# A change to a kernel

A Trainium2 kernel in raw Bass. Each change is traced through the code before it is run; then its result is given, and at the end why.

## The inputs

From the reference program:

~~~python
kernel_name = 'mk_decoder_postln_d4_seqx_r8_3918d8'
~~~

The reference program's inputs, by name, type and shape:

~~~text
x: float32 [8, 128, 256]
ctx_2048: float32 [8, 128, 256]
mask_BxS2_bk0: bool [8, 128]
L0_attn_w_qkv: float32 [3072, 256]
L0_attn_w_proj: float32 [256, 2048]
L0_xattn_Wq: float32 [512, 256]
L0_xattn_Wk: float32 [256, 64]
L0_xattn_Wv: float32 [256, 64]
L0_xattn_Wsk: float32 [256, 64]
L0_xattn_Wsv: float32 [256, 64]
L0_xattn_Wo: float32 [256, 256]
L0_ffn_weight: float32 [256, 256]
L0_ffn_lora_A: float32 [8, 16, 256]
L0_ffn_lora_B: float32 [8, 256, 16]
L0_ffn_router_w: float32 [8, 256]
L1_attn_Wq: float32 [256, 2048]
L1_attn_Wk: float32 [256, 2048]
L1_attn_Wv: float32 [256, 2048]
L1_attn_Wo: float32 [2048, 256]
L1_attn_lambda_init: float32 [16]
L1_xattn_gamma: float32 []
L1_ffn_gate_w: float32 [32, 256]
L1_ffn_Wg: float32 [32, 256, 96]
L1_ffn_Wu: float32 [32, 256, 96]
L1_ffn_Wd: float32 [32, 96, 256]
L1_ffn_cWg: float32 [16, 256, 128]
L1_ffn_cWu: float32 [16, 256, 128]
L1_ffn_cWd: float32 [16, 128, 256]
L2_attn_Wq: float32 [256, 256]
L2_attn_bq: float32 [256]
L2_attn_Wk: float32 [256, 256]
L2_attn_bk: float32 [256]
L2_attn_Wv: float32 [256, 256]
L2_attn_bv: float32 [256]
L2_attn_Wo: float32 [256, 256]
L2_attn_bo: float32 [256]
L2_xattn_w: float32 [256]
L2_xattn_u: float32 [256]
L2_ffn_Wg: float32 [16, 256]
L2_ffn_W1: float32 [16, 176, 256]
L2_ffn_W2: float32 [16, 256, 176]
L2_ffn_W3: float32 [16, 176, 256]
L2_ffn_W1s: float32 [352, 256]
L2_ffn_W2s: float32 [256, 352]
L2_ffn_W3s: float32 [352, 256]
L3_attn_in_proj_w: float32 [256, 1024]
L3_attn_conv_w: float32 [512, 1, 4]
L3_attn_conv_b: float32 [512]
L3_attn_x_proj_w: float32 [512, 160]
L3_attn_dt_proj_w: float32 [128, 512]
L3_attn_dt_proj_b: float32 [512]
L3_attn_out_proj_w: float32 [512, 256]
L3_attn_A_log: float32 [512, 16]
L3_attn_D_param: float32 [512]
L3_ffn_gate_w: float32 [8, 256]
L3_ffn_w1: float32 [8, 128, 256]
L3_ffn_w2: float32 [8, 256, 128]
L3_ffn_w3: float32 [8, 128, 256]
L3_ffn_sw1: float32 [128, 256]
L3_ffn_sw2: float32 [256, 128]
L3_ffn_sw3: float32 [128, 256]
~~~

## The kernel

This version passes the check below. Parts that the changes do not touch are left out, as marked.

~~~python
from collections import namedtuple
from contextlib import ExitStack
import numpy as np
import concourse.bass as bass
from concourse import mybir
F32 = mybir.dt.float32
F32R = mybir.dt.float32r
BF16 = mybir.dt.bfloat16
U16 = mybir.dt.uint16
U8 = mybir.dt.uint8
ALU = mybir.AluOpType
ACT = mybir.ActivationFunctionType
# ... lines 13 to 25 left out
CF = {}
CFN = 0
for _n, _w in (("id", 128), ("bm16", 8), ("cos", 128), ("sin", 128), ("lowq", 1), ("lowk", 1)):
    CF[_n] = (CFN, CFN + _w)
# ... lines 30 to 38 left out
def constants():
# ... lines 40 to 46 stand in the diff
    ang = (np.arange(1, 129, dtype=np.float32)[None, :] * theta[:, None].astype(np.float32)).astype(np.float32)
    cf[:, CF["cos"][0]:CF["cos"][1]] = np.cos(ang)
    cf[:, CF["sin"][0]:CF["sin"][1]] = np.sin(ang) * np.where(d < 8, -1.0, 1.0)[:, None]
# ... lines 50 to 62 left out
        for src, k0, n, col in segs:
# ... lines 64 to 91 left out
    def __init__(self, sem, base):
        self.sem, self.base = sem, base
    def at(self, n):
        return self.sem, (self.base + n if n > 0 else 0)
class Engine:
    def __init__(self, e, sem):
        self.e, self.sem, self.n, self.seen = e, sem, 0, {}
    def wait_ge(self, sem, value):
        if value > self.seen.get(sem, 0):
            self.seen[sem] = value
            self.e.wait_ge(sem, value)
    def up(self):
        self.n += 1
        return 1
    def settle(self):
        self.wait_ge(self.sem, self.n)
    def mm(self, o, l, r, start, stop):
        return self.e.matmul(o, l, r, start=start, stop=stop, skip_group_check=True)
    def act(self, o, i, f, bias=0.0, scale=1.0):
        return self.e.activation(o, i, f, bias=bias, scale=scale)
    def tt(self, o, a, b, op):
        return self.e.tensor_tensor(o, a, b, op)
    def ts(self, o, a, s1, op0, s2=None, op1=None):
        if op1 is None:
            return self.e.tensor_scalar(o, a, s1, None, op0)
        return self.e.tensor_scalar(o, a, s1, s2, op0, op1)
    def st3(self, o, a, s, b, op0, op1):
        return self.e.scalar_tensor_tensor(out=o, in0=a, scalar=s, in1=b, op0=op0, op1=op1)
    def red(self, o, i, op, negate=None):
        return self.e.tensor_reduce(o, i, AX, op, negate=negate)
    def scan(self, o, a, b, initial, op0, op1):
        return self.e.tensor_tensor_scan(o, a, b, initial, op0, op1)
def build(nc, A, out):
    with ExitStack() as ctx:
# ... lines 126 to 129 left out
        X = sb("X", [128, 8, 256])
        Y = sb("Y", [128, 8, 256])
        XT = sb("XT", [128, 2, 1024])
        CX = sb("CX", [128, 8, 256])
        CT = sb("CT", [128, 2, 1024])
        sm = sb("sm", [128, SMN])
        cf = sb("cf", [128, CFN])
        cb = sb("cb", [128, CBN], BF16)
        CR = sb("CR", [128, NSEL * 128], BF16)
        stt = sb("stt", [128, 8, 6])
        mv = sb("mv", [128, 8, 2])
        rs = sb("rs", [128, 8])
        half = sb("half", [128, 8])
# ... lines 143 to 151 left out
        banks = [ctx.enter_context(nc.psum_tensor(f"ps{i}", [128, 512], F32))[:, :] for i in range(8)]
        class Room:
            def __init__(self, *regions):
                self.left = [[t, 0, size] for t, size in regions]
            def take(self, n, dt=F32):
                w = n if dt != BF16 else (n + 1) // 2
                for r in self.left:
                    if r[1] + w <= r[2]:
                        a = r[0][:, r[1]:r[1] + w]
                        r[1] += w
                        return a.bitcast(dt) if dt == BF16 else a
                raise ValueError("no room")
            def ring(self, k, n):
                return [self.take(n) for _ in range(k)]
        def plain():
            return Room((AR0, 11312), (AR1, 12288))
        sems = {}
        sent = {}
        def stage(**counts):
            made = {}
            for name, n in counts.items():
                if name not in sems:
                    sems[name], sent[name] = sem("s_" + name), 0
                made[name] = Signal(sems[name], sent[name])
                sent[name] += n
            return namedtuple("Stage", made)(**made)
        s_own = {n: sem("s_own_" + n) for n in ("pe", "dve", "act", "pool", "sp")}
        s_x, s_c, s_n, s_y, s_al, s_sel, s_m, s_out = (sem("s_" + n) for n in ("x", "c", "n", "y", "al", "sel", "m", "out"))
# ... lines 180 to 187 left out
        def smc(n):
            return sm[:, SM[n][0]:SM[n][1]]
# ... lines 190 to 197 left out
        def tp(e, o, i):
            n = i.shape[0]
            return e.e.transpose(o, i, ident[0:n, 0:n])
# ... lines 201 to 206 left out
        def tok(b):
            return slice(128 * b, 128 * (b + 1))
# ... lines 209 to 214 left out
        def chunk(k):
# ... lines 216 to 261 stand in the diff
                self.hi = hi.rearrange("p (c n) -> p c n", c=2)
                self.lo = lo.rearrange("p (c n) -> p c n", c=2)
            def act(self, e):
                need_room(e, self.l)
                for b in range(8):
                    need_xt(e, self.l, b)
                    e.e.copy(self.hi[:, :, tok(b)], XT[:, :, tok(b)]).then_inc(self.T.xh.sem, 1)
# ... lines 269 to 274 left out
        def dve_soft(e, bank, E, m, n, w, done):
            s3 = bank[:, 0:n * w].rearrange("p (n w) -> p n w", n=n)
            e3 = E[:, 0:n * w].rearrange("p (n w) -> p n w", n=n)
            e.red(m[:, 0:n], s3, ALU.max).then_inc(e.sem, e.up())
            e.settle()
            e.tt(e3, s3, m[:, 0:n].unsqueeze(2).broadcast_to([128, n, w]), ALU.subtract).then_inc(done.sem, 1)
        def pe_turn(e, E, T, n=4):
# ... lines 282 to 284 left out
        class GroupedAttention:
            def __init__(self, l):
# ... lines 287 to 298 left out
                self.T = T = stage(xh=8, xs=8, wh=12, wl=12, worked=112, taken_a=24, taken_d=80, scored=32, softed=32,
                                   exped=32, rowed=32, scaled=32, turned=32, copied=32, valued=32, gathered=32)
# ... lines 301 to 306 left out
                self.place = {job: n for n, job in enumerate(order)}
# ... lines 308 to 314 stand in the diff
                    else:
                        d += 1
                        self.emptied[job] = T.taken_d.at(d)
# ... lines 318 to 552 left out
        class WindowAttention:
# ... lines 554 to 586 left out
            def pe(self, e):
# ... lines 588 to 619 left out
                for i in range(77):
                    B, t8 = divmod(i, 8)
                    if 0 <= i - 5 < 64:
                        j = i - 5
                        b, g = divmod(j, 8)
                        O = banks[(5, 1)[j // 4 % 2]]
# ... lines 626 to 638 left out
                    if i < 64:
# ... lines 640 to 650 left out
                        t.then_inc(T.scored.sem, 1)
# ... lines 652 to 658 stand in the diff
                            e.wait_ge(*T.vcopied.at(b + 3 if b + 3 <= 8 else 8))
                        e.wait_ge(*T.divided.at(2 * b + hf if hf else 0))
                        e.wait_ge(*T.lifted.at(2 * b + hf + 1))
# ... lines 662 to 821 left out
            def pool(self, e):
                T = self.T
# ... lines 824 to 830 stand in the diff
# ... lines 831 to 866 left out
        class DifferenceAttention:
            def __init__(self, l):
# ... lines 869 to 880 left out
                self.T = T = stage(xh=8, xs=8, wh=24, wl=24, worked=160, taken_a=64, taken_d=88, scored=64, softed=64,
                                   exped=64, rowed=64, scaled=64, joined=64, turned=64, copied=64, valued=64, gathered=64, lam=1)
# ... lines 883 to 888 left out
# ... lines 889 to 895 stand in the diff
# ... lines 896 to 975 left out
            def pe(self, e):
# ... lines 977 to 979 left out
                for i in range(70):
                    if i >= 6:
                        self.pe_job(e, ("o", i - 6))
                    if 0 <= i - 5 < 64:
# ... lines 984 to 989 left out
                        O = banks[4 + (2 * j + 1) % 3]
# ... lines 991 to 1135 left out
        class Routing:
            def __init__(self, l, room, E, k):
                self.l, self.E, self.k = l, E, k
                def three_d(n):
                    return room.take(8 * n).rearrange("p (b e) -> p b e", b=8)
                self.lg, self.pad, self.mk, self.ex = three_d(E), three_d(E + 8), three_d(E), three_d(E)
                self.top, self.cut = three_d(8), three_d(8)
                self.m, self.s, self.s2 = room.take(8), room.take(8), room.take(8)
            def pe(self, e, wr, done):
                E = self.E
# ... lines 1146 to 1152 left out
            def dve_logits(self, e, made):
                E = self.E
# ... lines 1155 to 1191 left out
        class Lora:
# ... lines 1193 to 1203 left out
            def pe(self, e):
# ... lines 1205 to 1207 left out
                for i in range(11):
                    b = i - 2
                    if 0 <= b < 8:
                        e.wait_ge(*T.weighted.at(b + 1))
                        e.wait_ge(*T.copied.at(b))
# ... lines 1213 to 1219 stand in the diff
                        e.mm(k, self.at[b % 2], self.wl, False, True).then_inc(T.wout.sem, 1)
# ... lines 1221 to 1264 left out
        class ColumnAttention:
# ... lines 1266 to 1275 left out
            def pe(self, e):
                T, l = self.T, self.l
                need_room(e, l)
                for i in range(71):
                    if 0 <= i - 4 < 64:
# ... lines 1281 to 1283 left out
                        O, P = banks[5 + b % 2], self.P[j % 3]
# ... lines 1285 to 1299 left out
                    if i < 64:
# ... lines 1301 to 1303 left out
                        e.wait_ge(*T.keyed.at(b + 1))
                        e.wait_ge(*T.softed.at(i - 2))
                        e.mm(banks[i % 3], X[:, b, tok(qc)], self.KB[b % 2][:, four(hp)], True, True).then_inc(T.scored.sem, 1)
# ... lines 1307 to 1313 stand in the diff
                        pe_turn_state(e, l, i // 8 - 1)
            def dve(self, e):
                T, l = self.T, self.l
                need_room(e, l)
                for i in range(71):
                    b = i // 8 - 1
                    if i % 8 == 4 and i >= 12:
                        o3 = banks[5 + b % 2][:, 0:272].rearrange("p (n e) -> p n e", e=17)
                        rc, ox = self.rc[b % 2], self.ox[b % 2]
# ... lines 1323 to 1339 left out
            def act(self, e):
# ... lines 1341 to 1344 left out
                for i in range(71):
                    if 0 <= i - 2 < 64:
                        j = i - 2
                        e.wait_ge(*T.turned.at(j + 1))
                        e.wait_ge(*T.valued.at(j - 2))
# ... lines 1350 to 1356 stand in the diff
                T, l = self.T, self.l
                need_room(e, l)
                e.e.memset(self.v4[:, :, :, 16:17], 1.0).then_inc(T.ones.sem, 1)
# ... lines 1360 to 1363 left out
                         cfc("bm16").unsqueeze(2).broadcast_to([128, 8, 256]), ALU.mult).then_inc(T.keyed.sem, 1)
# ... lines 1365 to 1553 left out
            def __init__(self, l):
                super().__init__(l, 40, 48, False)
                self.R = Routing(l, self.room, 32, 4)
                self.clamped = self.room.take(256).rearrange("p (b e) -> p b e", b=8)
                self.router = smc("r1")
# ... lines 1559 to 1581 left out
            def act(self, e):
                self.X.act(e)
                for u in range(3):
                    self.act_split(e, u)
                self.R.act_exp(e, self.T.lessmax, self.T.lexped)
                self.act_run(e)
        class SharedAndFourExperts(Experts):
            def __init__(self, l):
                super().__init__(l, 25, 17, False)
                self.R = Routing(l, self.room, 16, 4)
                self.router = smc("r2")
# ... lines 1593 to 1607 left out
            def act(self, e):
                self.X.act(e)
                for u in range(3):
                    self.act_split(e, u)
                self.R.act_exp(e, self.T.lessmax, self.T.lexped)
                self.act_run(e)
        class SharedAndTwoExperts(Experts):
            def __init__(self, l):
                super().__init__(l, 9, 9, True)
                self.R = Routing(l, self.room, 8, 2)
                self.clamped = self.room.take(64).rearrange("p (b e) -> p b e", b=8)
                self.router = smc("r3")
# ... lines 1620 to 1637 left out
            def act(self, e):
# ... lines 1639 to 1643 left out
                e.act(self.R.ex, self.R.lg, ACT.Exp, scale=-1.0).then_inc(T.lexped.sem, 1)
# ... lines 1645 to 1653 stand in the diff
                self.k3 = room.take(2048).rearrange("p (c n) -> p c n", c=2)
                self.v4 = room.take(8 * 16 * 17).rearrange("p (b h e) -> p b h e", b=8, h=16)
                self.tmp, self.KB = room.ring(4, 512), room.ring(4, 1024)
# ... lines 1657 to 1663 stand in the diff
                return 12 * n + 4 * x + 2 * c2 + rot
            def pe(self, e):
# ... lines 1666 to 1668 left out
                for n in range(2):
# ... lines 1670 to 1679 left out
                    for b in range(4 * n, 4 * n + 4):
                        m = 12 * n + 8 + b % 4
                        e.wait_ge(*T.taken.at(m - 1))
# ... lines 1683 to 1689 stand in the diff
                        e.wait_ge(*T.copied.at(j + 1))
                        e.wait_ge(*T.taken.at(12 * (b // 4) + 8 + b % 4 + 1))
# ... lines 1692 to 1698 left out
                    if 0 <= i - 3 < 32:
# ... lines 1700 to 1702 left out
                        pe_turn(e, self.E[j % 4], banks[(4, 6)[j % 2]]).then_inc(T.turned.sem, 1)
                    if i < 32:
# ... lines 1705 to 1711 stand in the diff
                             True).then_inc(T.scored.sem, 1)
# ... lines 1713 to 1731 stand in the diff
                for n in range(2):
# ... lines 1733 to 1744 left out
                    e.wait_ge(*T.ones.at(1))
                    for b in range(4 * n, 4 * n + 4):
                        m = 12 * n + 8 + b % 4
# ... lines 1748 to 1754 stand in the diff
                        rc = self.rc[b % 2]
                        e.wait_ge(*T.valued.at(4 * b + 4))
                        e.e.reciprocal(rc, o3[:, :, 16]).then_inc(e.sem, e.up())
                        e.settle()
# ... lines 1759 to 1793 stand in the diff
                e.e.memset(self.v4[:, :, :, 16:17], 1.0).then_inc(T.ones.sem, 1)
# ... lines 1795 to 1800 left out
                def keys(m):
                    b, c = divmod(m, 2)
                    e.wait_ge(*T.roped.at(4 * (b // 4) + 4))
                    e.wait_ge(*T.scored.at(2 * m - 6))
                    e.tt(self.KB[m % 4].rearrange("p (h n) -> p h n", h=8),
                         self.k3[:, c, tok(b)].unsqueeze(1).broadcast_to([128, 8, 128]),
# ... lines 1807 to 1928 stand in the diff
                room = plain()
# ... lines 1930 to 2038 left out
            def pe(self, e):
# ... lines 2040 to 2086 left out
                for i in range(130):
# ... lines 2088 to 2091 left out
                    if i % 4 == 1 and i < 124:
# ... lines 2093 to 2099 stand in the diff
            def dve_conv(self, e, q):
                T = self.T
                n, c = divmod(q, 4)
# ... lines 2103 to 2109 stand in the diff
                    t = e.st3(uc, h3[:, :, i:i + 128], self.cw[:, c, i:i + 1], uc, ALU.mult, ALU.add)
# ... lines 2111 to 2199 left out
            def act_silu_sum(self, e, n, k):
# ... lines 2201 to 2207 stand in the diff
                e.wait_ge(*T.gate.at(4 + c + 1))
# ... lines 2209 to 2386 left out
        class MemoryAttention:
            def __init__(self, l):
                self.l = l
                room = plain()
                self.m8 = room.take(1024, BF16).bitcast(U8)[:, 0:1024]
                self.MF, self.MN, self.any = room.take(1024), room.take(1024), room.take(8)
                self.E, self.P = room.ring(2, 512), room.ring(2, 512)
                self.m, self.r = room.ring(2, 4), room.ring(2, 4)
                self.T = stage(scored=2, softed=2, exped=2, turned=2, copied=2, valued=8)
            def pe(self, e):
# ... lines 2397 to 2399 left out
                for n in range(2):
# ... lines 2401 to 2406 left out
                    e.wait_ge(*T.exped.at(n + 1))
                    pe_turn(e, self.E[n], banks[4 + n]).then_inc(T.turned.sem, 1)
                    for b in range(4):
# ... lines 2410 to 2416 stand in the diff
                for b in (6, 7):
                    pe_turn_state(e, l, b)
# ... lines 2419 to 2452 left out
            def act(self, e):
# ... lines 2454 to 2461 left out
                for b in (6, 7):
                    act_copy_state(e, l, b)
# ... lines 2464 to 2471 stand in the diff
            starts.append(starts[-1] + 128 * n)
        with nc.Block() as block:
            @block.sync
            def _(raw):
# ... lines 2476 to 2506 left out
                for k in range(first_chunk[10], len(sizes)):
# ... lines 2508 to 2514 stand in the diff
            def _(raw):
# ... lines 2516 to 2519 left out
            def _(raw):
# ... lines 2521 to 2539 left out
    I = {k: np.asarray(v) for k, v in inputs.items()}
# ... lines 2541 to 2580 left out
        def up(a, s):
            z = np.zeros((3200, 256), np.float32)
            z[0:2816] = a.reshape(2816, 256)
            z[2816:3168] = s
            return z
# ... lines 2586 to 2615 left out
    cf, cb, al, sel = constants()
# ... lines 2617 to 2639 left out
~~~

## The check

Each version is built for the chip and then run in the instruction-level simulator with its race detector on. The run must end, and the outputs must be finite and agree with the reference within bounds. A version can fail by a data race, a semaphore race, a deadlock, NaN or inf, wrong values, a read of memory that it has not written, or a refusal by the build. The simulator fills memory that was never written with NaN and refuses most reads of bytes that still belong to an earlier tile.

## Change 1, to the kernel above

~~~diff
--- before.py
+++ after.py
@@ -40,7 +40,7 @@
     p = np.arange(128)
     cf = np.zeros((128, CFN), np.float32)
     cf[:, CF["id"][0]:CF["id"][1]] = np.eye(128)
-    cf[:, CF["bm16"][0]:CF["bm16"][1]] = (p[:, None] // 16 == np.arange(8)[None, :])
+    cf[:, CF["bm16"][0]:CF["bm16"][1]] = 0.25 * (p[:, None] // 16 == np.arange(8)[None, :])
     d = p % 16
     j = (d % 8).astype(np.float32)
     theta = np.float32(10000.0) ** (np.float32(-2.0) * j / np.float32(16))
@@ -216,46 +216,60 @@
             return W[:, k % 3, 0:sizes[k]]
         def loaded(k):
             return s_w[k % 3], 16 * (k // 3 + 1)
-        N = stage(added=96, aggr=96, rstd=96, normed=96, xturned=88, xt=88)
+        Ends = namedtuple("Ends", "added aggr rstd normed xturned xt")
+        N = {}
+        for _l in range(12):
+            if _l == 7:
+                N[_l] = Ends(*stage(added7=8, aggr7=8, rstd7=8, normed7=8, xturned7=8, xt7=8))
+            else:
+                N[_l] = Ends(*stage(added=8, aggr=8, rstd=8, normed=8, xturned=8, xt=8))
         def need_xt(e, l, b):
             if l == 0:
                 e.wait_ge(s_x, 16)
             else:
-                e.wait_ge(*N.xt.at(8 * (l - 1) + b + 1))
+                e.wait_ge(*N[l - 1].xt.at(b + 1))
         def need_x(e, l, b):
             if l == 0:
                 e.wait_ge(s_n, 16)
             else:
-                e.wait_ge(*N.normed.at(8 * (l - 1) + b + 1))
+                e.wait_ge(*N[l - 1].normed.at(b + 1))
         def need_room(e, l):
-            e.wait_ge(*N.added.at(8 * l))
+            if l > 0:
+                e.wait_ge(*N[l - 1].added.at(8))
         def dve_add(e, l, b, src, base=None, scalar=None):
             y = Y[:, b, :]
             need_x(e, l, b)
             if scalar is None:
-                e.tt(y, src, X[:, b, :] if base is None else base, ALU.add).then_inc(N.added.sem, 1)
+                e.tt(y, src, X[:, b, :] if base is None else base, ALU.add).then_inc(N[l].added.sem, 1)
             else:
-                e.st3(y, src, scalar, X[:, b, :], ALU.mult, ALU.add).then_inc(N.added.sem, 1)
-            e.wait_ge(*N.added.at(8 * l + b + 1))
+                e.st3(y, src, scalar, X[:, b, :], ALU.mult, ALU.add).then_inc(N[l].added.sem, 1)
+            e.wait_ge(*N[l].added.at(b + 1))
             e.e.bn_stats(stt[:, b, :], y).then_inc(e.sem, e.up())
             e.settle()
-            e.e.bn_aggr(mv[:, b, :], stt[:, b, :]).then_inc(N.aggr.sem, 1)
+            e.e.bn_aggr(mv[:, b, :], stt[:, b, :]).then_inc(N[l].aggr.sem, 1)
         def pool_rstd(e, l, b):
-            e.wait_ge(*N.aggr.at(8 * l + b + 1))
+            e.wait_ge(*N[l].aggr.at(b + 1))
             e.ts(rs[:, b:b + 1], mv[:, b, 1:2], 1e-5, ALU.add).then_inc(e.sem, e.up())
             e.settle()
-            e.tt(rs[:, b:b + 1], rs[:, b:b + 1], half[:, b:b + 1], ALU.pow).then_inc(N.rstd.sem, 1)
+            e.tt(rs[:, b:b + 1], rs[:, b:b + 1], half[:, b:b + 1], ALU.pow).then_inc(N[l].rstd.sem, 1)
         def dve_norm(e, l, b):
-            e.wait_ge(*N.rstd.at(8 * l + b + 1))
-            e.ts(X[:, b, :], Y[:, b, :], mv[:, b, 0:1], ALU.subtract, rs[:, b:b + 1], ALU.mult).then_inc(N.normed.sem, 1)
+            e.wait_ge(*N[l].rstd.at(b + 1))
+            e.ts(X[:, b, :], Y[:, b, :], mv[:, b, 0:1], ALU.subtract, rs[:, b:b + 1], ALU.mult).then_inc(N[l].normed.sem, 1)
+        def state_bank(l):
+            return banks[1 if l == 7 else 7][:, 0:256]
+        def need_state_bank(e, l, b):
+            if b:
+                e.wait_ge(*N[l].xt.at(b))
+            elif l > 0 and l != 7:
+                e.wait_ge(*N[l - 1].xt.at(8))
         def pe_turn_state(e, l, b):
-            e.wait_ge(*N.normed.at(8 * l + b + 1))
-            e.wait_ge(*N.xt.at(8 * l + b))
-            tp(e, banks[7][:, 0:128], X[:, b, 0:128])
-            tp(e, banks[7][:, 128:256], X[:, b, 128:256]).then_inc(N.xturned.sem, 1)
+            e.wait_ge(*N[l].normed.at(b + 1))
+            need_state_bank(e, l, b)
+            tp(e, state_bank(l)[:, 0:128], X[:, b, 0:128])
+            tp(e, state_bank(l)[:, 128:256], X[:, b, 128:256]).then_inc(N[l].xturned.sem, 1)
         def act_copy_state(e, l, b):
-            e.wait_ge(*N.xturned.at(8 * l + b + 1))
-            e.e.copy(XT[:, :, tok(b)], banks[7][:, 0:256].rearrange("p (c n) -> p c n", c=2)).then_inc(N.xt.sem, 1)
+            e.wait_ge(*N[l].xturned.at(b + 1))
+            e.e.copy(XT[:, :, tok(b)], state_bank(l).rearrange("p (c n) -> p c n", c=2)).then_inc(N[l].xt.sem, 1)
         class Halves:
             def __init__(self, l, T, hi, lo):
                 self.l, self.T = l, T
@@ -308,7 +322,7 @@
                 self.emptied, a, d = {}, 0, 0
                 for job in order:
                     if job[0] == "o" and job[1] == 7:
-                        self.emptied[job] = N.added.at(8 * l + job[2] + 1)
+                        self.emptied[job] = N[l].added.at(job[2] + 1)
                     elif self.by_act(job):
                         a += 1
                         self.emptied[job] = T.taken_a.at(a)
@@ -652,7 +666,7 @@
                     if (t8 == 2 or t8 == 5) and 1 <= B <= 8:
                         b, hf = B - 1, int(t8 == 5)
                         if hf == 0 and b:
-                            e.wait_ge(*N.added.at(8 * l + b))
+                            e.wait_ge(*N[l].added.at(b))
                         elif hf == 0:
                             e.wait_ge(*T.vcopied.at(2))
                         elif b < 6:
@@ -824,7 +838,7 @@
                 need_room(e, self.l)
                 for x in self.VP + [self.A, self.B, self.Y]:
                     if x is self.Y:
-                        e.wait_ge(*N.normed.at(8 * self.l))
+                        e.wait_ge(*N[self.l - 1].normed.at(8))
                     e.e.memset(x, 0.0).then_inc(T.zeroed.sem, 1)
                 for b in range(8):
                     pool_rstd(e, self.l, b)
@@ -889,7 +903,7 @@
                 self.emptied, a, d = {}, 0, 0
                 for job in order:
                     if job[0] == "o" and job[1] >= 56:
-                        self.emptied[job] = N.added.at(8 * l + job[1] - 56 + 1)
+                        self.emptied[job] = N[l].added.at(job[1] - 56 + 1)
                     elif self.by_act(job):
                         a += 1
                         self.emptied[job] = T.taken_a.at(a)
@@ -1213,7 +1227,7 @@
                         tp(e, banks[3][:, 0:128], self.a[b % 2]).then_inc(T.turned.sem, 1)
                         k = banks[4 + b % 2][:, 0:256]
                         if b >= 2:
-                            e.wait_ge(*N.added.at(8 * l + b - 1))
+                            e.wait_ge(*N[l].added.at(b - 1))
                         e.mm(k, XT[:, 0, tok(b)], self.wb[:, 0, :], True, False)
                         e.mm(k, XT[:, 1, tok(b)], self.wb[:, 1, :], False, False)
                         e.wait_ge(*T.copied.at(b + 1))
@@ -1307,7 +1321,7 @@
                     if i % 8 == 4 and i >= 12:
                         b = i // 8 - 1
                         e.wait_ge(*T.divided.at(b + 1))
-                        e.wait_ge(*N.xt.at(8 * l + b))
+                        need_state_bank(e, l, b)
                         tp(e, banks[7][:, 0:128], self.ox[b % 2][:, 0:128])
                         tp(e, banks[7][:, 128:256], self.ox[b % 2][:, 128:256]).then_inc(T.upright.sem, 1)
                     if i % 8 == 6 and i >= 14:
@@ -1350,7 +1364,7 @@
                         e.e.copy(self.P[j % 3], banks[3 + j % 2]).then_inc(T.copied.sem, 1)
                     if i < 64:
                         e.wait_ge(*T.softed.at(i + 1))
-                        e.act(self.E[i % 4], self.E[i % 4], ACT.Exp, scale=0.25).then_inc(T.exped.sem, 1)
+                        e.act(self.E[i % 4], self.E[i % 4], ACT.Exp).then_inc(T.exped.sem, 1)
                     if i % 8 == 6 and i >= 14:
                         act_copy_state(e, l, i // 8 - 1)
             def pool(self, e):
@@ -1645,9 +1659,9 @@
                 self.act_turn_shares(e)
                 self.act_run(e)
         class RotaryAttention:
-            def __init__(self, l):
-                self.l = l
-                room = plain()
+            def __init__(self, l, after):
+                self.l, self.after = l, after
+                room = after.room
                 w = chunk(first_chunk[l])
                 self.ws = [w[:, 512 * i:512 * (i + 1)].rearrange("p (c n) -> p c n", c=2) for i in range(6)]
                 self.q3 = room.take(2048).rearrange("p (c n) -> p c n", c=2)
@@ -1657,7 +1671,7 @@
                 self.E, self.P = room.ring(4, 512), room.ring(3, 512)
                 self.m, self.rc = room.ring(4, 4), room.ring(2, 16)
                 self.ox, self.oT = room.ring(2, 256), room.ring(2, 256)
-                self.T = stage(ones=1, made=24, taken=24, roped=8, keyed=16, scored=32, softed=32, exped=32, turned=32,
+                self.T = stage(ones=1, made=24, taken=24, roped=8, keyed=16, scored=32, maxed=32, exped=32, turned=32,
                                copied=32, valued=32, divided=8, upright=8, lifted=8, biased=8, wout=8)
                 released[first_chunk[l]] = self.T.wout.at(8)
             def made(self, n, x, c2, rot):
@@ -1683,7 +1697,7 @@
                         e.mm(banks[m % 2][:, 0:256], XT[:, 0, tok(b)], self.ws[4][:, 0, :], True, False)
                         e.mm(banks[m % 2][:, 0:256], XT[:, 1, tok(b)], self.ws[4][:, 1, :], False,
                              True).then_inc(T.made.sem, 1)
-                for i in range(41):
+                for i in range(49):
                     if 0 <= i - 5 < 32:
                         j = i - 5
                         b, r = divmod(j, 4)
@@ -1705,7 +1719,7 @@
                         b, r = divmod(i, 4)
                         c, hf = divmod(r, 2)
                         k = banks[2 + i % 2]
-                        e.wait_ge(*T.softed.at(i - 1))
+                        e.wait_ge(*T.exped.at(i - 1))
                         e.mm(k, identb, cbc("mc"), True, False)
                         e.wait_ge(*T.keyed.at(2 * b + c + 1))
                         e.mm(k, self.q3[:, c, tok(b)], self.KB[(2 * b + c) % 4][:, four(hf)], False,
@@ -1713,19 +1727,29 @@
                     b = (i - 9) // 4
                     if i >= 9 and i % 4 == 1 and b < 8:
                         e.wait_ge(*T.divided.at(b + 1))
-                        e.wait_ge(*T.taken.at(23))
-                        e.wait_ge(*T.lifted.at(b))
-                        tp(e, banks[0][:, 0:128], self.ox[b % 2][:, 0:128])
-                        tp(e, banks[0][:, 128:256], self.ox[b % 2][:, 128:256]).then_inc(T.upright.sem, 1)
+                        e.wait_ge(*T.taken.at(24))
+                        e.wait_ge(*N[l].added.at(b))
+                        if b >= 3:
+                            e.wait_ge(*N[l + 1].xt.at(b - 2))
+                        tp(e, banks[1][:, 0:128], self.ox[b % 2][:, 0:128])
+                        tp(e, banks[1][:, 128:256], self.ox[b % 2][:, 128:256]).then_inc(T.upright.sem, 1)
                     if i >= 10 and i % 4 == 2 and b < 8:
                         e.wait_ge(*T.lifted.at(b + 1))
-                        e.wait_ge(*T.taken.at(24))
-                        e.wait_ge(*N.added.at(8 * l + b))
                         e.mm(banks[1][:, 0:256], self.oT[b % 2][:, 0:128], self.ws[5][:, 0, :], True, False)
                         e.mm(banks[1][:, 0:256], self.oT[b % 2][:, 128:256], self.ws[5][:, 1, :], False,
                              True).then_inc(T.wout.sem, 1)
-                    if i >= 12 and i % 4 == 0:
-                        pe_turn_state(e, l, (i - 12) // 4)
+                    if 12 <= i < 41 and i % 4 == 0:
+                        b = (i - 12) // 4
+                        e.wait_ge(*self.after.T.decayarg.at(b))
+                        if b >= 2:
+                            e.wait_ge(*N[l + 1].added.at(b - 1))
+                        pe_turn_state(e, l, b)
+                    if i >= 18 and i % 4 == 2:
+                        self.after.pe_turn_out(e, (i - 18) // 4)
+                    if i >= 20 and i % 4 == 0:
+                        b = (i - 20) // 4
+                        e.wait_ge(*N[l].added.at(min(b + 3, 8)))
+                        pe_turn_state(e, l + 1, b)
             def dve(self, e):
                 T, l = self.T, self.l
                 need_room(e, l)
@@ -1748,7 +1772,8 @@
                         e.wait_ge(*T.made.at(m + 1))
                         e.tt(self.v4[:, b, :, 0:16], banks[m % 2][:, 0:256].rearrange("p (h d) -> p h d", h=16),
                              smc("bv").rearrange("p (h d) -> p h d", h=16), ALU.add).then_inc(T.taken.sem, 1)
-                for i in range(41):
+                self.after.dve_begin(e)
+                for i in range(49):
                     b = (i - 9) // 4
                     if i >= 9 and i % 4 == 1 and b < 8:
                         o3 = banks[5][:, 0:272].rearrange("p (n e) -> p n e", e=17)
@@ -1759,35 +1784,56 @@
                         e.wait_ge(*T.upright.at(b - 1))
                         e.tt(self.ox[b % 2].rearrange("p (n d) -> p n d", n=16), o3[:, :, 0:16],
                              rc.unsqueeze(2).broadcast_to([128, 16, 16]), ALU.mult).then_inc(T.divided.sem, 1)
-                    if i >= 11 and i % 4 == 3:
+                    if 11 <= i < 41 and i % 4 == 3:
                         b = (i - 11) // 4
                         e.wait_ge(*T.wout.at(b + 1))
                         e.wait_ge(*T.biased.at(b + 1))
                         dve_add(e, l, b, banks[1][:, 0:256])
-                    if i >= 12 and i % 4 == 0:
+                    if i >= 19 and i % 4 == 3:
+                        self.after.dve_add_out(e, (i - 19) // 4)
+                    if 12 <= i < 41 and i % 4 == 0:
                         dve_norm(e, l, (i - 12) // 4)
                     if i < 32:
                         e.wait_ge(*T.scored.at(i + 1))
-                        e.wait_ge(*T.turned.at(i - 3))
-                        dve_soft(e, banks[2 + i % 2], self.E[i % 4], self.m[i % 4], 4, 128, T.softed)
+                        e.wait_ge(*T.exped.at(i - 3))
+                        e.red(self.m[i % 4], banks[2 + i % 2].rearrange("p (h n) -> p h n", h=4), ALU.max,
+                              negate=True).then_inc(T.maxed.sem, 1)
+                    if 13 <= i < 42 and i % 4 == 1:
+                        self.after.dve_past(e, (i - 13) // 4)
+                    if 15 <= i < 44 and i % 4 == 3:
+                        self.after.dve_scans(e, (i - 15) // 4)
+                    if 16 <= i < 45 and i % 4 == 0:
+                        self.after.dve_parts(e, (i - 16) // 4)
+                    if i >= 19 and i % 4 == 3:
+                        dve_norm(e, l + 1, (i - 19) // 4)
             def act(self, e):
                 T, l = self.T, self.l
-                for i in range(41):
+                for i in range(49):
                     if 0 <= i - 3 < 32:
                         j = i - 3
                         e.wait_ge(*T.turned.at(j + 1))
                         e.wait_ge(*T.valued.at(j - 2))
                         e.e.copy(self.P[j % 3], banks[(4, 6)[j % 2]]).then_inc(T.copied.sem, 1)
+                    if 14 <= i < 43 and i % 4 == 2:
+                        self.after.act_decays(e, (i - 14) // 4)
+                    if 15 <= i < 44 and i % 4 == 3:
+                        self.after.act_mixes(e, (i - 15) // 4)
                     if i < 32:
-                        e.wait_ge(*T.softed.at(i + 1))
-                        e.act(self.E[i % 4], self.E[i % 4], ACT.Exp, scale=0.25).then_inc(T.exped.sem, 1)
+                        E, m = self.E[i % 4], self.m[i % 4]
+                        e.wait_ge(*T.maxed.at(i + 1))
+                        e.wait_ge(*T.turned.at(i - 3))
+                        for h in range(4):
+                            t = e.act(E[:, tok(h)], banks[2 + i % 2][:, tok(h)], ACT.Exp, bias=m[:, h:h + 1])
+                        t.then_inc(T.exped.sem, 1)
                     b = (i - 9) // 4
                     if i >= 9 and i % 4 == 1 and b < 8:
                         e.wait_ge(*T.upright.at(b + 1))
                         e.wait_ge(*T.wout.at(b - 1))
-                        e.e.copy(self.oT[b % 2], banks[0][:, 0:256]).then_inc(T.lifted.sem, 1)
-                    if i >= 12 and i % 4 == 0:
+                        e.e.copy(self.oT[b % 2], banks[1][:, 0:256]).then_inc(T.lifted.sem, 1)
+                    if 12 <= i < 41 and i % 4 == 0:
                         act_copy_state(e, l, (i - 12) // 4)
+                    if i >= 20 and i % 4 == 0:
+                        act_copy_state(e, l + 1, (i - 20) // 4)
             def pool(self, e):
                 T, l = self.T, self.l
                 need_room(e, l)
@@ -1807,122 +1853,124 @@
                          cfc("bm16").unsqueeze(2).broadcast_to([128, 8, 128]), ALU.mult).then_inc(T.keyed.sem, 1)
                 keys(0)
                 keys(1)
-                for i in range(41):
-                    if i >= 10 and i % 4 == 2 and i < 42:
+                for i in range(49):
+                    if i >= 19 and i % 4 == 3:
+                        pool_rstd(e, l + 1, (i - 19) // 4)
+                    if 10 <= i < 39 and i % 4 == 2:
                         b = (i - 10) // 4
                         need_x(e, l, b)
                         e.tt(X[:, b, :], X[:, b, :], smc("bo"), ALU.add).then_inc(T.biased.sem, 1)
-                    if i >= 11 and i % 4 == 3:
+                    if 11 <= i < 40 and i % 4 == 3:
                         pool_rstd(e, l, (i - 11) // 4)
+                    if 15 <= i < 44 and i % 4 == 3:
+                        self.after.pool_inflow(e, (i - 15) // 4)
+                    if 16 <= i < 45 and i % 4 == 0:
+                        self.after.pool_bonus(e, (i - 16) // 4)
+                    if 17 <= i < 46 and i % 4 == 1:
+                        self.after.pool_divide(e, (i - 17) // 4)
                     if i % 2 == 0 and i // 2 + 2 < 16:
                         keys(i // 2 + 2)
         class WeightedKeyValues:
             def __init__(self, l):
                 self.l = l
-                room = plain()
-                self.v = {n: room.take(16 * 129).rearrange("p (s t) -> p s t", s=16) for n in ("OS", "P", "Q")}
-                self.flat = [room.take(2048) for _ in range(6)]
-                self.t = [f.rearrange("p (s t) -> p s t", s=16) for f in self.flat]
-                self.k2 = XT[:, :, :].rearrange("p c n -> p (c n)")
-                self.k3 = self.k2.rearrange("p (s t) -> p s t", s=16)
-                self.c2 = CT[:, :, :].rearrange("p c n -> p (c n)")
-                self.T = stage(maxed=1, keptless=1, keyless=1, kept=1, keyed=1, bonusless=1, pastless=1, bonus=1, past=1,
-                               bonused=1, halved=8, divided=8, upright=8)
+                self.room = room = plain()
+                self.past, self.decay = banks[0][:, 0:256], banks[0][:, 256:512]
+                self.less, self.more, self.lessu, self.moreu = (room.take(256) for _ in range(4))
+                self.own, self.inflow, self.mix, self.bonus = (room.take(256) for _ in range(4))
+                self.P, self.Q, self.num, self.rec, self.y = (room.take(256) for _ in range(5))
+                self.T = stage(decayarg=8, decayed=8, mixed=8, inflow=8, bonused=8, halved=8, ydivided=8,
+                               yupright=8, edges=1)
+            @staticmethod
+            def by_half(t):
+                return t.rearrange("p (c n) -> p c n", c=2)
+            def values(self, b):
+                return CT[:, :, tok(b)]
+            def dve_begin(self, e):
+                for t in (self.decay, self.own, self.inflow):
+                    m = e.e.memset(self.by_half(t)[:, :, 0:1], 0.0)
+                m.then_inc(self.T.edges.sem, 1)
+                e.wait_ge(*self.T.edges.at(1))
+            def dve_past(self, e, b):
+                T, o = self.T, self.by_half(self.past)
+                turned = self.by_half(state_bank(self.l - 1))
+                e.wait_ge(*N[self.l - 1].xt.at(b + 1))
+                e.wait_ge(*T.halved.at(b))
+                e.e.memset(o[:, :, 0:1], -1e38).then_inc(e.sem, e.up())
+                for c in range(2):
+                    t = e.scan(o[:, c, 1:128], smc("w")[:, c:c + 1].broadcast_to([128, 127]), turned[:, c, 0:127], -1e38,
+                               ALU.add, ALU.max)
+                t.then_inc(e.sem, e.up())
+                e.settle()
+                e.tt(o, o, XT[:, :, tok(b)], ALU.subtract).then_inc(e.sem, e.up())
+                e.settle()
+                for c in range(2):
+                    w_, u_ = smc("w")[:, c:c + 1], smc("u")[:, c:c + 1]
+                    e.ts(self.by_half(self.less)[:, c], o[:, c], w_, ALU.add, 0.0, ALU.min)
+                    e.ts(self.by_half(self.more)[:, c], o[:, c], w_, ALU.add, 0.0, ALU.max)
+                    e.ts(self.by_half(self.lessu)[:, c], o[:, c], u_, ALU.subtract, 0.0, ALU.min)
+                    t = e.ts(self.by_half(self.moreu)[:, c], o[:, c], u_, ALU.subtract, 0.0, ALU.max)
+                t.then_inc(T.decayarg.sem, 1)
+            def act_decays(self, e, b):
+                T, h = self.T, self.by_half
+                e.wait_ge(*T.decayarg.at(b + 1))
+                e.wait_ge(*T.edges.at(1))
+                e.act(h(self.decay)[:, :, 1:128], h(self.less)[:, :, 0:127], ACT.Exp)
+                e.act(self.past, self.lessu, ACT.Exp)
+                e.act(h(self.own)[:, :, 1:128], h(self.more)[:, :, 0:127], ACT.Exp, scale=-1.0).then_inc(T.decayed.sem, 1)
+            def act_mixes(self, e, b):
+                T = self.T
+                e.wait_ge(*T.decayarg.at(b + 1))
+                e.wait_ge(*T.bonused.at(b))
+                e.act(self.mix, self.moreu, ACT.Exp, scale=-1.0).then_inc(T.mixed.sem, 1)
+            def pool_inflow(self, e, b):
+                T, h = self.T, self.by_half
+                e.wait_ge(s_y, 32)
+                e.wait_ge(*T.decayed.at(b + 1))
+                e.tt(h(self.inflow)[:, :, 1:128], h(self.own)[:, :, 1:128], self.values(b)[:, :, 0:127],
+                     ALU.mult).then_inc(T.inflow.sem, 1)
+            def dve_scans(self, e, b):
+                T = self.T
+                e.wait_ge(*T.inflow.at(b + 1))
+                e.scan(self.P, self.decay, self.inflow, 0.0, ALU.mult, ALU.add)
+                e.scan(self.Q, self.decay, self.own, 0.0, ALU.mult, ALU.add).then_inc(e.sem, e.up())
+            def pool_bonus(self, e, b):
+                T, h = self.T, self.by_half
+                e.wait_ge(*T.mixed.at(b + 1))
+                e.tt(h(self.bonus), h(self.mix), self.values(b), ALU.mult).then_inc(T.bonused.sem, 1)
+            def dve_parts(self, e, b):
+                T = self.T
+                e.settle()
+                e.wait_ge(*T.mixed.at(b + 1))
+                e.tt(self.num, self.past, self.P, ALU.mult).then_inc(e.sem, e.up())
+                e.tt(self.past, self.past, self.Q, ALU.mult).then_inc(e.sem, e.up())
+                e.settle()
+                e.tt(self.past, self.past, self.mix, ALU.add).then_inc(e.sem, e.up())
+                e.settle()
+                e.e.reciprocal(self.rec, self.past).then_inc(T.halved.sem, 1)
+            def pool_divide(self, e, b):
+                T = self.T
+                e.wait_ge(*T.halved.at(b + 1))
+                e.wait_ge(*T.bonused.at(b + 1))
+                e.tt(self.y, self.num, self.bonus, ALU.add).then_inc(e.sem, e.up())
+                e.settle()
+                e.tt(self.y, self.y, self.rec, ALU.mult).then_inc(T.ydivided.sem, 1)
+            def pe_turn_out(self, e, b):
+                T, y = self.T, self.by_half(self.y)
+                e.wait_ge(*T.ydivided.at(b + 1))
+                e.wait_ge(*T.decayarg.at(min(b + 2, 8)))
+                tp(e, banks[7][:, 0:128], y[:, 0])
+                tp(e, banks[7][:, 128:256], y[:, 1]).then_inc(T.yupright.sem, 1)
+            def dve_add_out(self, e, b):
+                e.wait_ge(*self.T.yupright.at(b + 1))
+                dve_add(e, self.l, b, banks[7][:, 0:256])
             def pe(self, e):
-                T, l, y = self.T, self.l, self.t[1]
-                need_room(e, l)
-                for b in range(9):
-                    if b < 8:
-                        k = banks[b % 2]
-                        e.wait_ge(*T.divided.at(2 * (b // 2) + 2))
-                        if b >= 2:
-                            e.wait_ge(*N.added.at(8 * l + b - 1))
-                        tp(e, k[:, 0:128], y[:, b, :])
-                        tp(e, k[:, 128:256], y[:, 8 + b, :]).then_inc(T.upright.sem, 1)
-                    if b:
-                        pe_turn_state(e, l, b - 1)
+                pass
             def dve(self, e):
-                T, l, v, t, flat = self.T, self.l, self.v, self.t, self.flat
-                w_, u_ = smc("w"), smc("u")
-                need_room(e, l)
-                e.e.memset(v["OS"][:, :, 0:1], -1e38)
-                e.e.memset(v["P"][:, :, 0:1], 0.0)
-                e.e.memset(v["Q"][:, :, 0:1], 0.0).then_inc(e.sem, e.up())
-                for s in range(16):
-                    c, b = divmod(s, 8)
-                    need_xt(e, l, b)
-                    m = e.scan(v["OS"][:, s, 1:129], w_[:, c:c + 1].broadcast_to([128, 128]), self.k3[:, s, :], -1e38, ALU.add,
-                               ALU.max)
-                m.then_inc(T.maxed.sem, 1)
-                before, after = v["OS"][:, :, 0:128], v["OS"][:, :, 1:129]
-                e.wait_ge(*T.maxed.at(1))
-                e.settle()
-                halves = [(c, slice(8 * c, 8 * c + 8)) for c in range(2)]
-                for c, ss in halves:
-                    m = e.st3(t[0][:, ss], before[:, ss], w_[:, c:c + 1], after[:, ss], ALU.add, ALU.subtract)
-                m.then_inc(T.keptless.sem, 1)
-                for c, ss in halves:
-                    e.ts(t[2][:, ss], self.k3[:, ss], u_[:, c:c + 1], ALU.add).then_inc(e.sem, e.up())
-                e.settle()
-                e.tt(t[3], t[2], before, ALU.max).then_inc(e.sem, e.up())
-                e.settle()
-                e.tt(t[2], t[2], t[3], ALU.subtract).then_inc(T.bonusless.sem, 1)
-                e.wait_ge(s_y, 32)
-                e.wait_ge(*T.keyed.at(1))
-                e.tt(flat[4], flat[1], self.c2, ALU.mult).then_inc(e.sem, e.up())
-                e.settle()
-                e.wait_ge(*T.kept.at(1))
-                for s in range(16):
-                    e.scan(v["P"][:, s, 1:129], t[0][:, s, :], t[4][:, s, :], 0.0, ALU.mult, ALU.add).then_inc(e.sem, e.up())
-                    e.scan(v["Q"][:, s, 1:129], t[0][:, s, :], t[1][:, s, :], 0.0, ALU.mult, ALU.add).then_inc(e.sem, e.up())
-                e.settle()
-                e.wait_ge(*T.past.at(1))
-                e.tt(t[4], t[3], v["P"][:, :, 0:128], ALU.mult).then_inc(e.sem, e.up())
-                e.settle()
-                e.wait_ge(*T.bonused.at(1))
-                e.tt(flat[4], flat[4], flat[5], ALU.add).then_inc(e.sem, e.up())
-                e.tt(t[0], t[3], v["Q"][:, :, 0:128], ALU.mult).then_inc(e.sem, e.up())
-                e.settle()
-                e.tt(flat[0], flat[0], flat[2], ALU.add).then_inc(e.sem, e.up())
-                e.settle()
-                d4 = flat[0].rearrange("p (c b t) -> p c b t", c=2, b=8)
-                for b in range(0, 8, 2):
-                    for c in range(2):
-                        e.e.reciprocal(d4[:, c, b:b + 2], d4[:, c, b:b + 2]).then_inc(T.halved.sem, 1)
-                for b in range(9):
-                    if b < 8:
-                        e.wait_ge(*T.upright.at(b + 1))
-                        dve_add(e, l, b, banks[b % 2][:, 0:256])
-                    if b:
-                        dve_norm(e, l, b - 1)
+                pass
             def act(self, e):
-                T, l, flat = self.T, self.l, self.flat
-                e.wait_ge(*T.keptless.at(1))
-                e.act(flat[0], flat[0], ACT.Exp).then_inc(T.kept.sem, 1)
-                e.wait_ge(*T.keyless.at(1))
-                e.act(flat[1], flat[1], ACT.Exp).then_inc(T.keyed.sem, 1)
-                e.wait_ge(*T.bonusless.at(1))
-                e.act(flat[2], flat[2], ACT.Exp).then_inc(T.bonus.sem, 1)
-                e.wait_ge(*T.pastless.at(1))
-                e.act(flat[3], flat[3], ACT.Exp).then_inc(T.past.sem, 1)
-                for b in range(8):
-                    act_copy_state(e, l, b)
+                pass
             def pool(self, e):
-                T, l, v, t, flat = self.T, self.l, self.v, self.t, self.flat
-                e.wait_ge(*T.maxed.at(1))
-                e.tt(t[1], self.k3, v["OS"][:, :, 1:129], ALU.subtract).then_inc(T.keyless.sem, 1)
-                e.wait_ge(*T.bonusless.at(1))
-                e.tt(t[3], v["OS"][:, :, 0:128], t[3], ALU.subtract).then_inc(T.pastless.sem, 1)
-                e.wait_ge(s_y, 32)
-                e.wait_ge(*T.bonus.at(1))
-                e.tt(flat[5], flat[2], self.c2, ALU.mult).then_inc(T.bonused.sem, 1)
-                y4, n4, d4 = (flat[i].rearrange("p (c b t) -> p c b t", c=2, b=8) for i in (1, 4, 0))
-                for b in range(0, 8, 2):
-                    for c in range(2):
-                        e.wait_ge(*T.halved.at(b + c + 1))
-                        e.tt(y4[:, c, b:b + 2], n4[:, c, b:b + 2], d4[:, c, b:b + 2], ALU.mult).then_inc(T.divided.sem, 1)
-                for b in range(8):
-                    pool_rstd(e, l, b)
+                pass
         class Mamba:
             def __init__(self, l):
                 self.l = l
@@ -2093,7 +2141,7 @@
                         self.pe_spread(e, i // 4 + 1)
                 for b in range(10):
                     if b < 8:
-                        e.wait_ge(*N.added.at(8 * l + b - 2 if b > 2 else 0))
+                        e.wait_ge(*N[l].added.at(b - 2 if b > 2 else 0))
                         self.pe_out(e, b, banks[4 + b % 3][:, 0:256])
                     if b > 1:
                         pe_turn_state(e, l, b - 2)
@@ -2103,7 +2151,7 @@
                 h3, uc = self.HP[q % 3], self.u[n][:, c, :].rearrange("p (b t) -> p b t", b=4)
                 e.wait_ge(*T.filled.at(q + 1))
                 if n:
-                    e.wait_ge(*N.normed.at(8 * self.l))
+                    e.wait_ge(*N[self.l - 1].normed.at(8))
                 e.ts(uc, h3[:, :, 0:128], self.cw[:, c, 0:1], ALU.mult, smc("cb")[:, c:c + 1], ALU.add).then_inc(e.sem, e.up())
                 for i in range(1, 4):
                     e.settle()
@@ -2201,7 +2249,7 @@
                 T = self.T
                 e.wait_ge(*T.summed4.at(n + 1))
                 if n:
-                    e.wait_ge(*N.normed.at(8 * self.l))
+                    e.wait_ge(*N[self.l - 1].normed.at(8))
                 e.act(self.u[n][:, 3, :], k, ACT.Silu, bias=smc("cb")[:, 3:4]).then_inc(T.silued.sem, 1)
             def act_gate(self, e, c, k):
                 T = self.T
@@ -2410,7 +2458,7 @@
                         m = 4 * n + b
                         e.wait_ge(*T.copied.at(n + 1))
                         if m >= 2:
-                            e.wait_ge(*N.added.at(8 * l + m - 1))
+                            e.wait_ge(*N[l].added.at(m - 1))
                         e.mm(banks[2 + m % 2][:, 0:256], self.P[n][:, tok(b)], CX[:, m, :], True, True).then_inc(T.valued.sem, 1)
                         if b:
                             pe_turn_state(e, l, m - 1 if n == 0 else m - 2)
@@ -2464,8 +2512,9 @@
             def pool(self, e):
                 for b in range(8):
                     pool_rstd(e, self.l, b)
+        wkv = WeightedKeyValues(7)
         layers = [GroupedAttention(0), WindowAttention(1), Lora(2), DifferenceAttention(3), ColumnAttention(4),
-                  LargeAndSmallExperts(5), RotaryAttention(6), WeightedKeyValues(7), SharedAndFourExperts(8), Mamba(9),
+                  LargeAndSmallExperts(5), RotaryAttention(6, wkv), wkv, SharedAndFourExperts(8), Mamba(9),
                   MemoryAttention(10), SharedAndTwoExperts(11)]
         starts = [0]
         for n in sizes:
@@ -2508,7 +2557,7 @@
                     weights(k)
                 layers[11].sp_shares(e, 9)
                 for b in range(8):
-                    e.wait_ge(*N.normed.at(88 + b + 1))
+                    e.wait_ge(*N[11].normed.at(b + 1))
                     e.e.dma_start(out[b], X[:, b, :]).then_inc(s_out, 16)
                 e.wait_ge(s_out, 128)
             @block.tensor
~~~

### Trace

1. Hunks in order.
- `bm16` is scaled by 0.25.
- `N` becomes one stage per layer. Layer 7 gets its own semaphores (`added7`...). `state_bank(7)` is bank 1, all others bank 7. `need_state_bank` is new.
- Grouped, Window, Difference, Lora, Mamba, Memory and sync hunks: `N.x.at(8*l+k)` becomes `N[l].x.at(k)`, and in Window and Mamba `N.normed.at(8*l)` becomes `N[l-1].normed.at(8)`.
- ColumnAttention: `need_state_bank`; the Exp loses `scale=0.25`.
- RotaryAttention: shares `after.room`, loops run to 49, max goes to `m` on DVE, Exp reads banks 2/3, `ox` is transposed into bank 1, layer 7 is interleaved.
- WeightedKeyValues: works per block, `past` and `decay` in bank 0 (PSUM), output transposed through bank 7.

2. Renumbering. `at(n)` gives `base + n`, and 0 when n ≤ 0. Shared bases run 0, 8, ..., 48 for layers 0 to 6, then 56, 64, 72, 80 for layers 8 to 11. `xt` of layer 11 is declared but never waited on in printed lines. Where the new form is `N[l].x.at(b)`, it becomes no wait at b=0:
- Rotary PE, `N[l].added.at(b)` at b=0: this was the need_room value; `T.divided.at(1)` comes from a DVE that already ran `need_room`.
- `need_state_bank` restores `N[l-1].xt.at(8)` for b=0. Layer 8 waits `N[7].xt.at(8)`, which implies ACT finished layer 6's copies earlier in its stream.
- Layer 8's `need_room` waits `added7` at 8, so bank 7's last reader `dve_add_out(7)` is done.

3. Scale. Both printed `bm16` readers mask keys; scores shrink by 0.25 and both Exps lose their 0.25. The `mc` mask is now unscaled, hence stronger. `negate=True` gives −max as bias. Other readers of `bm16` may sit in lines left out.

4. Space. Room is 11312 + 12288 words. WKV takes 13×256 = 3328. Then q3 2048, k3 2048 and v4 2176 bring AR0 to 9600; three `tmp` of 512 bring it to 11136. AR1: one `tmp` 512, KB 4096, E 2048, P 1536, ox and oT 1024, total 9216; `m` and `rc` (48) fit AR0. Both regions fit.

5. Bank 1 sequence on PE for block b: upright at i=4b+9, wout at 4b+10, then layer 7's state turn at i=20+4c.
- upright(b) waits `N[l].added.at(b)` (DVE read wout(b−1)) and, for b≥3, `N[l+1].xt.at(b-2)`. upright(3) at i=21 waits xt7=1, the copy of turn7(0) at i=20.
- turn7(c) waits `added.at(min(c+3,8))`: c=0 at i=20 waits for dve_add(6,2), the reader of wout(2) from i=18. c=5 at i=40 waits 8, DVE i=39.
- wout(b) waits `lifted.at(b+1)`.
- upright(0) waits `taken.at(24)`. All closed.

6. Bank 7 sequence: turn6(b) at i=12+4b, ACT copy, `dve_past(b)` scan, `pe_turn_out(c)` at 18+4c, `dve_add_out(c)`.
- `dve_past` reads after `N[6].xt.at(b+1)`, so ACT is out of the bank.
- turn6(b) waits `decayarg.at(b)` and `N[l+1].added.at(b-1)`: turn6(2) at i=20 waits added7=1, from DVE i=19.
- `pe_turn_out(0)` waits `decayarg.at(2)`, DVE i=17; c=7 waits 8, DVE i=41. No overlap.

7. Bank 0 first write. `dve_begin` memsets `decay` column 0 of each half right after DVE's own `taken` reads of banks 0 and 1. The last bank 0 read is m=22; the memset follows on the same FIFO queue, into columns 256 and 384. For the v4 reads these are disjoint from `[:, 0:256]`. The earlier rope reads of bank 0 are left out; those may span 512 columns, and waits on `T.made` behind PE's `T.taken.at(m-1)` follow them. PE's last write to bank 0 is awaited through `T.made.at(23)`.

8. Bank 0 between ACT and DVE. The Trainium skill, "PSUM — Partial Sum Buffer", makes any two engines in one bank and quadrant a collision. ACT `act_decays(b)` enters after `decayarg(b+1)`, whose writer is the last DVE access of `dve_past`. DVE re-enters at `dve_scans(b)` after `inflow(b+1)`, which follows `decayed(b+1)`, attached to the last of the three activations. `dve_past(b+1)` waits `halved.at(b+1)`. `act_mixes` touches SBUF only. Accesses alternate.

9. Operand legality. Each DVE op has one PSUM tensor: scan reads `turned` plus SBUF `w`; `tt(o, o, XT)`; scans read `decay`; `tt(num, past, P)`; `reciprocal(rec, past)`. All PSUM writes are fp32. The scan reads bank 7 and writes bank 0. Pool operands (`own`, `mix`, `num`, `rec`, `y`, CT) are SBUF.

10. Reuse of single buffers across b.
- `less`, `more`, `lessu`: rewritten after `halved(b)`, which follows `inflow` and `decayed`. `moreu`: `dve_parts` waited `mixed`.
- `own`: ACT rewrites after `decayarg(b+2)`, later than the Q scan and the inflow product.
- `inflow`: Pool rewrites after `decayed(b+2)`, past the scans.
- `mix`: ACT waits `bonused.at(b)`; DVE's read precedes `halved`, then `decayarg`.
- `num`, `rec`: does DVE at i=20+4b overwrite before `pool_divide(b)` at i=17+4b reads? `dve_add_out(b)` at i=19+4b waits `yupright(b+1)`, which follows `ydivided(b+1)`. Also `inflow(b+2)` follows on Pool. Ordered.
- `y`: `pool_divide(b+1)` waits `halved(b+2)`, DVE i=20+4b, after `yupright(b+1)` was awaited at 19+4b.
- `bonus`: Pool writes at i=20+4b after its own reads at 17+4b; `mixed(b+2)` follows `decayarg(b+2)` from DVE i=17+4b, which does not wait on `ydivided(b+1)`. But Pool at i=19+4b waits `aggr7(b+1)`, downstream of `ydivided(b+1)`. Closed.
- `P`: the P scan carries no increment; the Q scan behind it does, and `settle` covers both on the FIFO queue. The next P scan follows `halved`.

11. Shared X, Y, XT, `mv`, `rs`. `dve_add(7,b)` waits normed6(b+1). `dve_norm(7,b)` overwrites `X[:, b]`, read by turn6(b); `dve_past(b)` waited on xt6(b+1), which follows it. copy7(b) writes `XT[tok(b)]` after xturned7, normed7, hence after `dve_past(b)`. `rs` rewritten after aggr7, downstream of normed6.

12. Scores. ACT reads bank 2/3 after `maxed(i+1)`; PE rewrites after `exped(i-1)`; `m` rewritten after `exped(i-3)`; E after `turned(i-3)`.

13. Deadlock, trips 17 to 21. DVE 17: divide(2), max(17), past(1) needing xt6(2) from ACT 16. Pool 17 divides block 0. PE 18: wout(2), `pe_turn_out(0)`. ACT 18: decays(1) precedes Exp(18); needs DVE 17 only. DVE 19: add(6,2), add_out(0), max(19) needs scored(20), which needs exped(18); scans(1) needs Pool 19 inflow, behind rstd7(0) and rstd6(2), both fed earlier in DVE 19; norm7(0). Pool 18's bias(2) needs only layer 5. PE 20: turn6(2) needs normed6(3), first in DVE 20; turn7(0). ACT 19 mixes(1) waits bonused(1), Pool 16. Tail: past(7) at 41, scans 43, parts 44, divide 45, turn-out 46, add 47, copy 48. Every count reaches 8. No cycle.

14. Values. o_t = running max before t; d = o_t − k_t. Old keep exp(o_t + w − max) equals exp(min(d+w, 0)); own exp(k − max) equals exp(−max(d+w, 0)). Shifting by one with zero edges resets the 256-long scan at each half. `past` = exp(min(d−u, 0)), `mix` = exp(−max(d−u, 0)), matching. At t=0, d ≈ −1e38 stays finite, past 0, mix 1, denominator 1. Column 0 of `decay` persists, as later writers touch only columns 1:128 of it.

15. Forecast. No fault follows from the printed lines. The riskiest access is bank 0 shared by DVE and ACT, closed by `e.wait_ge(*T.inflow.at(b + 1))` and `e.wait_ge(*T.decayarg.at(b + 1))`. Residual risk lies in unseen `bm16` readers, layer 7's six semaphores of its own and scans with PSUM operands. A pass is expected.

Verdict before the run: it passes the check (chance of passing: 66 in 100).

### Result

The version passed the check. It also gave the right result on a Trainium2 chip.

## Why change 1 passed

A near version failed with a data race:

~~~text
PsumBankConflict: PSUM bank conflict (core 0): DVE WRITE(ps0) and the earlier PE WRITE(ps0) both use PSUM bank 0, partitions 0-31, and nothing orders them: the earlier instruction is PE instruction #6196 and engine DVE is only synchronized with PE instructions through #6194.
Prior Instruction I-8271 :  PE Matmult out=[dt.float32@ps0_set+128:[[512, 128], [1, 128]]] in=[dt.float32@cf_set:[[394, 128], [1, 128]], dt.float32@AR1_set+8576:[[12288, 128], [1, 128]]] start_tensor_calc=True stop_tensor_calc=True is_transpose=True tile_size=(128, 128) tile_position=(0, 0)  update:S[s_upright]++1
[cut]
~~~

From that version to this one (the hunks that bear on the fault; 9 others are left out):

~~~diff
--- before.py
+++ after.py
@@ -1730,18 +1730,25 @@
                         e.wait_ge(*T.taken.at(24))
                         e.wait_ge(*N[l].added.at(b))
-                        tp(e, banks[0][:, 0:128], self.ox[b % 2][:, 0:128])
-                        tp(e, banks[0][:, 128:256], self.ox[b % 2][:, 128:256]).then_inc(T.upright.sem, 1)
+                        if b >= 3:
+                            e.wait_ge(*N[l + 1].xt.at(b - 2))
+                        tp(e, banks[1][:, 0:128], self.ox[b % 2][:, 0:128])
+                        tp(e, banks[1][:, 128:256], self.ox[b % 2][:, 128:256]).then_inc(T.upright.sem, 1)
                     if i >= 10 and i % 4 == 2 and b < 8:
                         e.wait_ge(*T.lifted.at(b + 1))
-                        e.mm(banks[0][:, 0:256], self.oT[b % 2][:, 0:128], self.ws[5][:, 0, :], True, False)
-                        e.mm(banks[0][:, 0:256], self.oT[b % 2][:, 128:256], self.ws[5][:, 1, :], False,
+                        e.mm(banks[1][:, 0:256], self.oT[b % 2][:, 0:128], self.ws[5][:, 0, :], True, False)
+                        e.mm(banks[1][:, 0:256], self.oT[b % 2][:, 128:256], self.ws[5][:, 1, :], False,
                              True).then_inc(T.wout.sem, 1)
                     if 12 <= i < 41 and i % 4 == 0:
-                        e.wait_ge(*self.after.T.decayarg.at((i - 12) // 4))
-                        pe_turn_state(e, l, (i - 12) // 4)
+                        b = (i - 12) // 4
+                        e.wait_ge(*self.after.T.decayarg.at(b))
+                        if b >= 2:
+                            e.wait_ge(*N[l + 1].added.at(b - 1))
+                        pe_turn_state(e, l, b)
                     if i >= 18 and i % 4 == 2:
                         self.after.pe_turn_out(e, (i - 18) // 4)
-                    if i >= 19 and i % 4 == 3:
-                        pe_turn_state(e, l + 1, (i - 19) // 4)
+                    if i >= 20 and i % 4 == 0:
+                        b = (i - 20) // 4
+                        e.wait_ge(*N[l].added.at(min(b + 3, 8)))
+                        pe_turn_state(e, l + 1, b)
             def dve(self, e):
                 T, l = self.T, self.l
@@ -1782,5 +1789,7 @@
                         e.wait_ge(*T.wout.at(b + 1))
                         e.wait_ge(*T.biased.at(b + 1))
-                        dve_add(e, l, b, banks[0][:, 0:256])
+                        dve_add(e, l, b, banks[1][:, 0:256])
+                    if i >= 19 and i % 4 == 3:
+                        self.after.dve_add_out(e, (i - 19) // 4)
                     if 12 <= i < 41 and i % 4 == 0:
                         dve_norm(e, l, (i - 12) // 4)
@@ -1825,9 +1830,9 @@
                         e.wait_ge(*T.upright.at(b + 1))
                         e.wait_ge(*T.wout.at(b - 1))
-                        e.e.copy(self.oT[b % 2], banks[0][:, 0:256]).then_inc(T.lifted.sem, 1)
+                        e.e.copy(self.oT[b % 2], banks[1][:, 0:256]).then_inc(T.lifted.sem, 1)
                     if 12 <= i < 41 and i % 4 == 0:
                         act_copy_state(e, l, (i - 12) // 4)
-                    if i >= 19 and i % 4 == 3:
-                        act_copy_state(e, l + 1, (i - 19) // 4)
+                    if i >= 20 and i % 4 == 0:
+                        act_copy_state(e, l + 1, (i - 20) // 4)
             def pool(self, e):
                 T, l = self.T, self.l
@@ -1870,9 +1875,9 @@
                 self.l = l
                 self.room = room = plain()
-                self.past, self.decay = banks[0][:, 256:512], banks[7][:, 256:512]
+                self.past, self.decay = banks[0][:, 0:256], banks[0][:, 256:512]
                 self.less, self.more, self.lessu, self.moreu = (room.take(256) for _ in range(4))
                 self.own, self.inflow, self.mix, self.bonus = (room.take(256) for _ in range(4))
                 self.P, self.Q, self.num, self.rec, self.y = (room.take(256) for _ in range(5))
-                self.T = stage(decayarg=8, mixarg=8, decayed=8, mixed=8, inflow=8, bonused=8, halved=8, ydivided=8,
+                self.T = stage(decayarg=8, decayed=8, mixed=8, inflow=8, bonused=8, halved=8, ydivided=8,
                                yupright=8, edges=1)
             @staticmethod
~~~

The tightest place is bank 0, which holds `past` and `decay` and is written by both DVE and ACT. The deciding rule comes from the Trainium skill, "PSUM — Partial Sum Buffer": two engines in one bank and quadrant collide even on disjoint columns. The message applies the same rule.

The near version kept `past` in `banks[0][:, 256:512]` while PE transposed `ox` into columns 0 to 255 of that bank. The prior instruction is the second transpose of the pair: it writes `ps0_set+128` and raises `s_upright`. Its source `AR1_set+8576` is 512 + 4096 + 2048 + 1536 + 256 + 128, the second half of `ox[1]`, so b is odd. The block is likely b=1 at i=13. The DVE write is not printed; it is likely the memset in `dve_past(0)` on that trip. Having raised `divided`, DVE met no wait on `upright` for that block.

The passing version takes PE out of bank 0 once the projections are made: `tp(e, banks[1][:, 0:128], self.ox[b % 2][:, 0:128])`, the `wout` matmuls and their readers all use bank 1. Bank 1 is also layer 7's state bank, guarded by `N[l + 1].xt.at(b - 2)` and `N[l].added.at(min(b + 3, 8))`. In bank 0, ACT enters after `T.decayarg.at(b + 1)` and DVE returns after `T.inflow.at(b + 1)`.

The trace in hindsight. Steps 5, 7 and 8 decided it: bank 1 taken in turn, PE's last bank 0 write awaited through `T.made.at(23)`, and ACT and DVE alternating in bank 0. The sums 9600, 11136 and 9216 recount, and the offset 8576 in the message agrees with that layout. Steps 2, 3 and 7 rested on left-out lines: layer 8's `need_room`, other `bm16` readers and the `mc` values, the rope reads of bank 0. Step 6 skipped `pe_turn_out(7)` against `dve_add_out(6)`; `halved` at 8 (DVE i=44, after the add at 43) closes it. The pass and the chip run settle the doubts on `bm16`, the semaphore count and scans with PSUM operands.

To carry over. When two layers are interleaved and working buffers move into PSUM, list every engine that touches each bank, trip by trip, and find a wait between each pair. Disjoint columns of one bank do not separate two engines.
